# A change to a kernel

A Trainium2 kernel in raw Bass. Each change is traced through the code before it is run; then its result is given, and at the end why.

## The inputs

From the reference program:

~~~python
kernel_name = 'mk_xattn_ffn_d4_seqx_r8_39cdc7'
~~~

The reference program's inputs, by name, type and shape:

~~~text
x: float32 [8, 256, 128]
ctx_2048: float32 [8, 256, 256]
mask_BxS2_if0: int32 [8, 256]
mask_BxS2_fk1: float32 [8, 256]
L0_xattn_Wq: float32 [128, 1024]
L0_xattn_Wkv: float32 [256, 2048]
L0_xattn_null_kv: float32 [2, 64]
L0_xattn_Wout: float32 [1024, 128]
L0_xattn_ln_scale: float32 [128]
L0_xattn_ln_bias: float32 [128]
L0_ffn_W_r: float32 [128, 128]
L0_ffn_W_k: float32 [128, 128]
L0_ffn_W_v: float32 [128, 128]
L0_ffn_mu_r: float32 [128]
L0_ffn_mu_k: float32 [128]
L1_xattn_W_in: float32 [128, 128]
L1_xattn_b_in: float32 [128]
L1_xattn_g_res: float32 [128]
L1_xattn_g_init: float32 [256]
L1_ffn_weight: float32 [128, 128]
L1_ffn_aux_weight1: float32 [128, 128]
L1_ffn_aux_weight2: float32 [128, 128]
L1_ffn_bias: float32 [128]
L2_xattn_w_qkv: float32 [384, 128]
L2_xattn_w_proj: float32 [128, 128]
L2_xattn_b_proj: float32 [128]
L2_ffn_router_w: float32 [8, 128]
L2_ffn_w1_w: float32 [8, 512, 128]
L2_ffn_w1_b: float32 [8, 512]
L2_ffn_w2_w: float32 [8, 128, 512]
L2_ffn_w2_b: float32 [8, 128]
L2_ffn_wg_w: float32 [8, 512, 128]
L2_ffn_wg_b: float32 [8, 512]
L3_xattn_W_src: float32 [256, 256]
L3_xattn_b_src: float32 [256]
L3_xattn_W_tgt: float32 [128, 128]
L3_xattn_b_tgt: float32 [128]
L3_xattn_W_out: float32 [128, 256]
L3_xattn_b_out: float32 [128]
L3_ffn_router_w: float32 [128, 8]
L3_ffn_router_b: float32 [8]
L3_ffn_sw1: float32 [128, 256]
L3_ffn_sb1: float32 [256]
L3_ffn_sw2: float32 [256, 128]
L3_ffn_sb2: float32 [128]
L3_ffn_rw1: float32 [8, 128, 256]
L3_ffn_rb1: float32 [8, 256]
L3_ffn_rw2: float32 [8, 256, 128]
L3_ffn_rb2: float32 [8, 128]
~~~

## The kernel

This version passes the check below. Parts that the changes do not touch are left out, as marked.

~~~python
from contextlib import ExitStack
import numpy as np
import concourse.bass as bass
from concourse import mybir
F32 = mybir.dt.float32
F32R = mybir.dt.float32r
BF16 = mybir.dt.bfloat16
I32 = mybir.dt.int32
ALU = mybir.AluOpType
ACT = mybir.ActivationFunctionType
AX = mybir.AxisListType
P = 128
B, T, D = 8, 256, 128
CTX = 256
PAIRS = B // 2
TT = T // P
NT = 2 * TT
N = 2 * T
EPS = 1e-5
EPS_OUT = 1e-6
GH = 4
RING = 3
H0, D0 = 16, 64
H2, D2 = 16, 8
H3, D3 = 8, 16
NE = 8
F2 = 512
FT2 = F2 // P
F3 = 256
FT3 = F3 // P
E3 = NE + 1
NEG = -1.0e30
SLOT2, SLOT3 = 32, 64
MASKROW = 48
MROW = P - 1
class Attn:
    def __init__(self, name, groups_of_batch, halves, scale, srow):
        self.name, self.gpb, self.halves, self.scale, self.srow = name, groups_of_batch, halves, scale, srow
        self.groups = 2 * groups_of_batch
        self.items = GH * halves
        self.keys = 2 * P * halves
A0 = Attn("L0", H0 // GH, 1, float(D0) ** -0.5, D0)
A2 = Attn("L2", H2 // GH, 2, float(D2) ** -0.5, MROW)
A3 = Attn("L3", H3 // GH, 1, float(D3) ** -0.5, MROW)
def order(a):
    for q in range(2):
        yield "project", 0, q
        yield "take", 0, q
    for q in range(2):
        yield "split", 0, q
    yield "before", 0, 0
    yield from (("scores", 0, c) for c in range(GH))
    yield "project", 1, 0
    yield "take", 1, 0
    yield "turn", 0, 0
    yield "project", 1, 1
    yield "take", 1, 1
    for q in range(2):
        yield "split", 1, q
    late = []
    for u in range(a.groups):
        near, far = u + 1 < a.groups, u + 2 < a.groups
        for k in range(4):
            if near and k < 2:
                yield "scores", u + 1, 2 * k
            if far and k == 3:
                yield "project", u + 2, 1
            if near and k == 2:
                yield "turn", u + 1, 0
            for n in range(k * a.items // 4, (k + 1) * a.items // 4):
                yield "exp", u, n
                if n == k * a.items // 4:
                    if near and k < 2:
                        yield "scores", u + 1, 2 * k + 1
                    if far and k == 2:
                        yield "take", u + 2, 0
                if late and (late[0][0] != "values" or n % GH == 1):
                    yield late.pop(0)
                    if late and late[0][0] == "tail" and late[0][2] == 0:
                        yield late.pop(0)
                if n % GH == GH - 1:
                    late.append(("values", u, n // GH))
                    if n == a.items - 1 and u % a.gpb == a.gpb - 1:
                        late += [("tail", u // a.gpb, phase) for phase in range(3)]
            if far and k == 1:
                yield "project", u + 2, 0
            if far and k == 2:
                yield "split", u + 2, 0
            if far and k == 3:
                yield "take", u + 2, 1
                yield "split", u + 2, 1
    yield from late
EARLY = [("wq0", H0 * D0), ("ident", P), ("wk0", 2 * H0 * D0), ("wv0", 2 * H0 * D0),
         ("tri", 2 * T), ("decay", 2 * T), ("iota", T), ("srow", 2), ("nkcol", 1), ("esum", 4 * 32),
         ("nullv", H0 // 2 * P), ("wout0", H0 // 2 * D), ("sel0", H0 // 2 * P), ("wcT", D),
         ("a1", D), ("a2", D)]
LATE = [("wr", D), ("wk", D), ("wv", D), ("mu", 2), ("win", D), ("gres", 1),
        ("wq2", 4 * P), ("wk2", 4 * P), ("perm2", 4 * P), ("wv2", D), ("wp2", 2 * D), ("rt2", NE),
        ("bg2", NE * FT2), ("b12", NE * FT2), ("gb", 9), ("b2e", D), ("etri", NE * NE),
        ("wq3", 4 * P), ("wk3", 2 * 4 * P), ("bq3", 4), ("bk3", 4), ("msel", 4), ("wv3", 2 * D),
        ("wox3", D), ("wo3", 2 * D), ("rt3", NE), ("fw1", E3 * F3), ("fb1", E3 * FT3),
        ("fw2", E3 * FT3 * D), ("fb2", D)]
ROWS = [("nk", D0), ("ls0", D), ("lb0", D), ("ginit", D), ("bin", D), ("bff1", D), ("bp2", D),
        ("bv3", D), ("bo3", D), ("rb3", NE), ("sb2", D)]
SCRATCH = ("tri", "nullv", "wcT", "a1", "a2")
def signals():
    s = {}
    s.update(w_early=0, w_late=0, rows=0, pl=0, pre_dve=0, pre_pe=0, pre_act=0, pre_pool=0)
# ... lines 109 to 112 left out
    s.update(p_ss=1, p_rp=1, p_hp=1, p_eq=1, p_bd=1, p_bds=1, p_pb=1, p_g=1, p_dep=1, p_deps=1,
             p_pd=1, p_pds=1)
    for a in (A0, A2, A3):
        g, n = a.groups, a.name
        s.update({f"{n}proj": 2 * g, f"{n}score": 8 * g, f"{n}max": 8 * g, f"{n}mt": g, f"{n}mte": g,
                  f"{n}mrow": 16 * g, f"{n}st": a.items * g, f"{n}p": a.items * g,
                  f"{n}pv": a.halves * g})
    s.update(L0act=2 * 2 * A0.groups, L0qkr=2 * A0.groups, L0v=8, L0ve=8, L0o=A0.groups, L0oe=A0.groups,
             L0nul=2, L0pn=2, L0rr=2, L0r=8, L0rm=8, L0y=2, L0ys=2, L0yr=2, L0yx=2, L0init=1, xlb=1)
    s.update(f_a=1, f_r=1, f_k=1, f_rp=1, f_kp=1, f_th=1, f_kr=1, f_ka=1, f_v=1)
# ... lines 123 to 125 left out
    s.update(L3tm=2 * A3.groups, L3bp=2 * A3.groups,
             L3k=2 * A3.groups, L3q=GH * A3.groups, L3v=1, L3vt=1, L3ve=1, L3mask=1, L3xb=1)
    for n in ("L2", "L3"):
        s.update({f"{n}oe": 2, f"{n}tn": 2, f"{n}on": 2, f"{n}tb": 2, f"{n}ont": 2, f"{n}y": 2,
                  f"{n}yx": 2})
# ... lines 131 to 135 left out
    s.update(w_in0=64, w_in1=64, sb2x=1)
    return s
def program(nc, t, steps):
    sig = signals()
    sig.update(dve=steps[0], pool=steps[1])
    made = {}
    with ExitStack() as ctx:
        def sb(name, shape, dt=F32, where=None):
            return (where or ctx).enter_context(nc.sbuf_tensor(name + "_sb", shape, dt))
        S = {n: ctx.enter_context(nc.semaphore(n + "_sem")) for n in sig}
# ... lines 146 to 193 left out
        def region():
            return ExitStack()
# ... lines 196 to 227 left out
        bank = [ctx.enter_context(nc.psum_tensor(f"bank{i}", [P, 512], F32)) for i in range(8)]
        SB_, TB, OB, PJ, PX = bank[0:2], bank[2:4], bank[4:6], bank[6], bank[7]
        def turn(eng, it):
            base = {}
            for k in sorted({sig[n] for n in sig if sig[n]}):
                base[k] = eng.alloc_register(f"base{k}")
                eng.reg_alu(base[k], it, k, ALU.mult)
            return base, eng.alloc_register("count")
        def count(eng, regs, name, n=None, cut=False):
            base, value = regs
            n = sig[name] if n is None else n
            assert 0 < n <= sig[name], (name, n)
            eng.reg_add(value, base[sig[name]], n)
            if cut:
                eng.wait_ge(S[name], 1)
            return value
        def four(ap):
            return ap.rearrange("p (n d) -> p n d", n=NT)
        block = ctx.enter_context(nc.Block())
        def stack_row(a, u):
            if a is A0:
                return qk0[D0:D0 + 1, u % RING, :, 0, 0:T], mT[:, :]
            q = q2 if a is A2 else q3
            return q[MROW:MROW + 1, u % RING, :, :].bitcast(F32), mTr[:, :].bitcast(F32)
        @block.sync
        def _(sp):
            def load_pair(i, first):
                sp.dma_start(xin[:, :, :], t["x"][i].rearrange("p (n d) -> p n d", n=NT)).then_inc(S["x_in"], 16)
                sp.dma_start(ctxT[:, :, :, :], t["ctxT"][i].rearrange("p (k b j) -> p k b j", k=2, b=2)).then_inc(S["ctx_in"], 16)
                sp.dma_start(ctxN[:, :, :], t["ctxN"][i].rearrange("p (n d) -> p n d", n=NT)).then_inc(S["ctx_in"], 16)
                sp.dma_start(maskB[:, :], t["maskrow"][i].broadcast_to([P, N])).then_inc(S["ctx_in"], 16)
                sp.dma_start(maskC[:, :], t["maskcol"][i]).then_inc(S["ctx_in"], 16)
# ... lines 260 to 269 left out
                def at_cut(name, n=None):
                    return count(sp, regs, name, n, cut=True)
                def rows_of_maxima(a):
                    for u in range(a.groups):
                        sp.wait_ge(S[a.name + "mte"], at_cut(a.name + "mte", u + 1))
                        dst, src = stack_row(a, u)
                        sp.dma_start(dst, src).then_inc(S[a.name + "mrow"], 16)
                def expert(e):
                    if e >= 2:
                        sp.wait_ge(S["g_y"], at_cut("g_y", FT2 * (e - 1)))
                    sp.dma_start(stream[:, e % 2, :, :], t["experts"][e].rearrange("p (k f) -> p k f", k=3))\
                      .then_inc(S[f"w_in{e % 2}"], 16)
# ... lines 282 to 298 left out
        def _(pe):
# ... lines 300 to 315 left out
            with pe.Fori(0, PAIRS) as it:
                regs = turn(pe, it)
                def at(name, n=None):
                    return count(pe, regs, name, n)
                def norm_transposes(part):
                    for n in range(NT):
                        pe.wait_ge(S["xn"], at("xn", NT * part + n + 1))
                        m = pe.transpose(PX[:, n * P:(n + 1) * P], xn[:, n, :], ident[:, :])
                    m.then_inc(S["tr"], 1)
# ... lines 325 to 341 left out
                def depool_2():
                    pe.wait_ge(S["p_bds"], at("p_bds"))
                    for b in range(2):
                        for q in range(TT):
                            m = mm(SB_[1][:, b * T:(b + 1) * T], bds[:, b * TT + q, :], trib[:, q, :],
                                   start=(b == q == 0), stop=(q == 1), skip_group_check=True)
                    m.then_inc(S["p_pb"], 1)
                def depool_3():
                    pe.wait_ge(S["p_g"], at("p_g"))
                    pe.wait_ge(S["p_deps"], at("p_deps"))
                    for b in range(2):
                        for q in range(TT):
                            for s in range(TT):
                                m = mm(TB[1][:, (b * TT + q) * P:(b * TT + q + 1) * P],
                                       gsel[:, s, b, q * P:(q + 1) * P], dep[:, b * TT + s, :],
                                       start=(b == q == s == 0), stop=(s == 1), skip_group_check=True)
                    m.then_inc(S["p_pd"], 1)
                def project0(u, q):
                    b, pair = u // A0.gpb, 2 * (u % A0.gpb) + q
                    cols = slice(pair * P, (pair + 1) * P)
                    n = 2 * u + q
                    if n:
                        pe.wait_ge(S["L0act"], at("L0act", 2 * n))
                        pe.wait_ge(S["L0qkr"], at("L0qkr", n))
                    mm(PJ[:, 0:T], w["wq0"][:, cols], xnT[:, b * T:(b + 1) * T], start=True, stop=True)
                    for k in range(2):
                        m = mm(PJ[:, T:2 * T], w["wk0"][:, k * H0 * D0:][:, cols], ctxT[:, k, b, :],
                               start=(k == 0), stop=(k == 1), skip_group_check=True)
                    m.then_inc(S["L0proj"], 1)
                def project2(u, q):
                    b, s = u // A2.gpb, u % A2.gpb
                    if 2 * u + q:
                        pe.wait_ge(S["L2k"], at("L2k", u)) if q == 0 else pe.wait_ge(S["L2q"], at("L2q", GH * (u + 1)))
                    sl = slice(s * P, (s + 1) * P)
                    if q == 0:
                        m = mm(PJ[:, 0:T], w["wq2"][:, sl], xnT[:, b * T:(b + 1) * T], start=True, stop=True)
                    else:
                        mm(PJ[:, 0:T], w["perm2"][:, sl], ctxT[:, 0, b, :], start=True, stop=True)
                        m = mm(PJ[:, T:2 * T], w["wk2"][:, sl], xnT[:, b * T:(b + 1) * T],
                               start=True, stop=True, skip_group_check=True)
                    m.then_inc(S["L2proj"], 1)
                def project3(u, q):
                    b, s = u // A3.gpb, 2 * (u % A3.gpb) + q
                    n = 2 * u + q
                    if n:
                        pe.wait_ge(S["L3tm"], at("L3tm", n))
                    mm(PJ[:, 0:T], w["wq3"][:, s * P:(s + 1) * P], xnT[:, b * T:(b + 1) * T], start=True, stop=True)
                    for k in range(2):
                        m = mm(PJ[:, T:2 * T], w["wk3"][:, (k * 4 + s) * P:(k * 4 + s + 1) * P], ctxT[:, k, b, :],
                               start=(k == 0), stop=(k == 1), skip_group_check=True)
                    m.then_inc(S["L3proj"], 1)
                def scores(a, u, c):
                    for i in range(TT):
                        n = 8 * u + TT * c + i
                        if n >= 2:
                            pe.wait_ge(S[a.name + "max"], at(a.name + "max", n - 1))
                        dst = SB_[n % 2]
                        if a is A0:
                            if i == 0 and c % 2 == 0:
                                pe.wait_ge(S["L0qkr"], at("L0qkr", 2 * u + c // 2 + 1))
                            rows = slice(D0 * (c % 2), D0 * (c % 2 + 1))
                            m = mm(dst[:, 0:T + 2], qkr0[rows, u % 2, c // 2, 0, i * P:(i + 1) * P],
                                   qkr0[rows, u % 2, c // 2, 1, :],
                                   start=True, stop=True)
                        elif a is A2:
                            if i == 0 and c == 0:
                                pe.wait_ge(S["L2q"], at("L2q", GH * (u + 1)))
                                pe.wait_ge(S["L2k"], at("L2k", u + 1))
                            m = mm(dst[:, :], q2[0:MROW, u % RING, c, i * P:(i + 1) * P], k2[0:MROW, u % RING, :],
                                   start=True, stop=True)
                        else:
                            if i == 0 and c % 2 == 0:
                                pe.wait_ge(S["L3q"], at("L3q", 2 * (2 * u + c // 2 + 1)))
                                pe.wait_ge(S["L3k"], at("L3k", 2 * u + c // 2 + 1))
                            m = mm(dst[:, 0:T], q3[0:MROW, u % RING, c, i * P:(i + 1) * P],
                                   k3[0:MROW, u % RING, c // 2, :], start=True, stop=True)
                        m.then_inc(S[a.name + "score"], 1)
                def turn_maxima(a, u):
                    pe.wait_ge(S[a.name + "max"], at(a.name + "max", 8 * (u + 1)))
                    if u:
                        pe.wait_ge(S[a.name + "mte"], at(a.name + "mte", u))
                    if a is A0 and u == a.gpb + 1:
                        pe.wait_ge(S["L0yx"], at("L0yx", 1))
                    for i in range(TT):
                        src = nmS[:, u // a.gpb, i, u % a.gpb:P:32] if a is A0 else nm[:, u % 2, i, :]
                        m = pe.transpose(PX[0:GH, i * P:(i + 1) * P], src, ident[:, :])
                    m.then_inc(S[a.name + "mt"], 1)
                def scores_T(a, u, h, c):
                    n = a.items * u + GH * h + c
                    if n >= 2:
                        pe.wait_ge(S[a.name + "p"], at(a.name + "p", n - 1))
                    if h == c == 0:
                        pe.wait_ge(S[a.name + "mrow"], at(a.name + "mrow", 16 * (u + 1)))
                    dst = TB[n % 2]
                    for j in range(2):
                        key = slice((2 * h + j) * P, (2 * h + j + 1) * P)
                        if a is A0:
                            k, q = qk0[0:D0 + 1, u % RING, c, 1, key], qk0[0:D0 + 1, u % RING, c, 0, 0:T]
                        elif a is A2:
                            k, q = k2[:, u % RING, key], q2[:, u % RING, c, :]
                        else:
                            k, q = k3[:, u % RING, c // 2, key], q3[:, u % RING, c, :]
                        m = mm(dst[:, j * T:(j + 1) * T], k, q, start=(j == 0), stop=(j == 1), skip_group_check=True)
                    m.then_inc(S[a.name + "st"], 1)
                def values(a, u, h):
                    pe.wait_ge(S[a.name + "p"], at(a.name + "p", a.items * u + GH * (h + 1)))
                    b, g = u // a.gpb, u % a.gpb
                    buf = (a.halves * u + h) % 2
                    if a is A0:
                        if u:
                            pe.wait_ge(S["L0oe"], at("L0oe", u))
# ... lines 453 to 460 left out
                        m.then_inc(S["L0o"], 1)
                        if b and g == 0:
                            pe.wait_ge(S["L0rm"], at("L0rm", 4))
                        for j in range(2):
                            for c in range(GH):
                                m = mm(OB[1][32 * c:32 * c + 32, 0:T], w["esum"][:, g * 32:(g + 1) * 32],
                                       pbuf[:, buf, c, j * T:(j + 1) * T],
                                       start=(g == j == 0), stop=(g == a.gpb - 1 and j == 1), skip_group_check=True)
                        m.then_inc(S["L0pv"], 1)
                        return
                    if b and g == h == 0:
                        pe.wait_ge(S[a.name + "oe"], at(a.name + "oe", 1))
                    vv = v2 if a is A2 else v3
                    of_set = H2 // (2 * GH) if a is A2 else 1
                    s, first = g // of_set, g % of_set == 0
                    for j in range(2):
                        for c in range(GH):
                            m = mm(OB[0][32 * c:32 * c + 32, s * T:(s + 1) * T], vv[:, b, 2 * h + j, GH * g + c, :],
                                   pbuf[:, buf, c, j * T:(j + 1) * T], start=(first and h == j == 0),
                                   stop=(g % of_set == of_set - 1 and h == a.halves - 1 and j == 1),
                                   skip_group_check=True)
                    m.then_inc(S[a.name + "pv"], 1)
                def finish0(b):
                    pe.wait_ge(S["L0mte"], at("L0mte", A0.gpb * (b + 1) if b else A0.gpb + 1))
                    mm(PX[:, 0:T], wn0[:, :], xnT[:, b * T:(b + 1) * T], start=True, stop=False, skip_group_check=True)
                    for i in range(TT):
                        m = mm(PX[:, i * P:(i + 1) * P], nmS[:, b, i, :], ident[:, :], start=False, stop=(i == 1),
                               skip_group_check=True)
                    m.then_inc(S["L0nul"], 1)
                    pe.wait_ge(S["L0rr"], at("L0rr", b + 1))
                    for q in range(4):
                        dst = PX if q % 2 == 0 else OB[1]
                        if q >= 2:
                            pe.wait_ge(S["L0rm"], at("L0rm", 4 * b + q - 1))
                        for k in range(2):
                            m = mm(dst[:, k * T:(k + 1) * T], w["sel0"][:, (2 * q + k) * P:(2 * q + k + 1) * P],
                                   rr[:, :], start=(k == 0), stop=(k == 1), skip_group_check=True)
                        m.then_inc(S["L0r"], 1)
                    pe.wait_ge(S["L0rm"], at("L0rm", 4 * b + 4))
                    for i in range(TT):
                        for q in range(H0 // 2):
                            mm(PX[:, i * P:(i + 1) * P], oT0[:, q, i * P:(i + 1) * P], w["wout0"][:, q * D:(q + 1) * D],
                               start=(i == q == 0), stop=False, skip_group_check=True)
                        m = mm(PX[:, i * P:(i + 1) * P], pn[:, i * P:(i + 1) * P], nvw[:, :], start=False, stop=True,
                               skip_group_check=True)
                    m.then_inc(S["L0y"], 1)
                def finish(a, b, phase):
                    n = a.name
                    if phase == 0:
                        pe.wait_ge(S[n + "oe"], at(n + "oe", b + 1))
                        if b:
# ... lines 512 to 516 left out
                        m.then_inc(S[n + "tn"], 1)
                    elif phase == 1:
                        pe.wait_ge(S[n + "on"], at(n + "on", b + 1))
                        for k in range(NT):
                            m = pe.transpose(OB[1][:, k * P:(k + 1) * P], on[:, k, :], ident[:, :])
                        m.then_inc(S[n + "tb"], 1)
                    else:
                        pe.wait_ge(S[n + "ont"], at(n + "ont", b + 1))
                        wo = w["wp2"] if a is A2 else w["wo3"]
                        for i in range(TT):
                            dst = OB[1][:, i * P:(i + 1) * P]
# ... lines 528 to 533 left out
                        m.then_inc(S[n + "y"], 1)
                def attention(a, project, before, tail):
                    for step, u, n in order(a):
                        if step == "project":
                            project(u, n)
                        elif step == "scores":
                            scores(a, u, n)
                        elif step == "before":
                            before()
                        elif step == "turn":
                            turn_maxima(a, u)
                        elif step == "exp":
                            scores_T(a, u, n // GH, n % GH)
                        elif step == "values":
                            values(a, u, n)
                        elif step == "tail":
                            tail(u, n)
                def values0():
                    n = 0
                    for b in range(2):
# ... lines 554 to 564 left out
                def values2():
                    for n in range(NT):
                        m = mm(TB[0][:, n * P:(n + 1) * P], xnT[:, n * P:(n + 1) * P], w["wv2"][:, :],
                               start=(n == 0), stop=True, skip_group_check=True)
                    m.then_inc(S["L2v"], 1)
                    pe.wait_ge(S["L2ve"], at("L2ve", 4))
                    pe.wait_ge(S["L2ext"], at("L2ext"))
                def values3():
                    for n in range(NT):
                        for k in range(2):
                            m = mm(TB[0][:, n * P:(n + 1) * P], ctxT[:, k, n // TT, (n % TT) * P:(n % TT + 1) * P],
                                   w["wv3"][:, k * D:(k + 1) * D], start=(n == k == 0), stop=(k == 1),
                                   skip_group_check=True)
                    m.then_inc(S["L3v"], 1)
                    pe.wait_ge(S["L3ve"], at("L3ve"))
                def tokens_by(lhs, wgt, dst, name):
                    for n in range(NT):
                        m = mm(dst[:, n * P:(n + 1) * P], lhs[:, n * P:(n + 1) * P], wgt, start=(n == 0), stop=True,
                               skip_group_check=True)
                    m.then_inc(S[name], 1)
                def route(part, n, rt_):
                    pe.wait_ge(S["xT"], at("xT", part + 1))
                    for k in range(NT):
                        m = mm(PJ[:, k * NE:(k + 1) * NE], xnT[:, k * P:(k + 1) * P], rt_[:, :], start=(k == 0),
                               stop=True, skip_group_check=True)
                    m.then_inc(S[n + "lg"], 1)
                def gate_bias(n, b2):
                    pe.wait_ge(S[n + "gate"], at(n + "gate"))
                    for k in range(NT):
                        m = pe.transpose(PX[0:NE, k * P:(k + 1) * P], gates[:, k, :], ident[:, :])
                    m.then_inc(S[n + "gt"], 1)
                    pe.wait_ge(S[n + "gts"], at(n + "gts"))
                    for k in range(NT):
                        m = mm(PJ[:, k * P:(k + 1) * P], gT[:, k * P:(k + 1) * P], b2, start=(k == 0), stop=True,
                               skip_group_check=True)
                    m.then_inc(S[n + "bias"], 1)
                depool_1()
                norm_transposes(0)
                depool_2()
                pe.wait_ge(S["xT"], at("xT", 1))
                pe.wait_ge(S["L0init"], at("L0init"))
                depool_3()
                pe.wait_ge(S["p_pds"], at("p_pds"))
                attention(A0, project0, values0, lambda b, phase: finish0(b) if phase == 0 else None)
                norm_transposes(1)
                pe.wait_ge(S["w_late"], 16 * len(LATE))
                pe.wait_ge(S["f_k"], at("f_k"))
                mm(TB[0][:, :], w["wk"][:, :], xk, start=True, stop=True).then_inc(S["f_kp"], 1)
                pe.wait_ge(S["f_r"], at("f_r"))
                tokens_by(xr, w["wr"][:, :], SB_[0], "f_rp")
                pe.wait_ge(S["f_ka"], at("f_ka"))
                tokens_by(ka, w["wv"][:, :], SB_[1], "f_v")
                norm_transposes(2)
                pe.wait_ge(S["xT"], at("xT", 3))
                pe.wait_ge(S["L1w"], at("L1w"))
                tokens_by(xnT, win[:, :], SB_[0], "L1y")
                norm_transposes(3)
                pe.wait_ge(S["xT"], at("xT", 4))
                tokens_by(xnT, wc[:, :], SB_[1], "L1fy")
                norm_transposes(4)
                pe.wait_ge(S["xT"], at("xT", 5))
                pe.wait_ge(S["L2init"], at("L2init"))
                attention(A2, project2, values2, lambda b, phase: finish(A2, b, phase))
                norm_transposes(5)
                route(5, "L2", w["rt2"])
                def expert_out2(n):
                    e, f = n // FT2, n % FT2
                    pe.wait_ge(S["g_h"], at("g_h", n + 1))
                    if f == 0 and e >= 2:
                        pe.wait_ge(S["g_ty"], at("g_ty", e - 1))
                    for k in range(NT):
                        m = mm(OB[e % 2][:, k * P:(k + 1) * P], hb[:, n % 3, k * P:(k + 1) * P],
                               stream[:, e % 2, 2, f * P:(f + 1) * P], start=(f == 0 and k == 0), stop=(f == FT2 - 1),
                               skip_group_check=True)
                    m.then_inc(S["g_y"], 1)
# ... lines 640 to 662 left out
                def expert_out3(n):
                    e, f = n // FT3, n % FT3
                    pe.wait_ge(S["h_h"], at("h_h", n + 1))
                    if f == 0 and e >= 2:
                        pe.wait_ge(S["h_ty"], at("h_ty", e - 1))
                    for k in range(NT):
                        m = mm(OB[e % 2][:, k * P:(k + 1) * P], hb[:, n % 3, k * P:(k + 1) * P],
                               w["fw2"][:, n * D:(n + 1) * D], start=(f == 0 and k == 0), stop=(f == FT3 - 1),
                               skip_group_check=True)
                    m.then_inc(S["h_y"], 1)
# ... lines 673 to 683 left out
        def _(act):
# ... lines 685 to 687 left out
            with act.Fori(0, PAIRS) as it:
                regs = turn(act, it)
                def at(name, n=None):
                    return count(act, regs, name, n)
                def norm_out(part):
                    act.wait_ge(S["tr"], at("tr", part + 1))
                    f(xnT[:, :], PX[:, :], ACT.Copy).then_inc(S["xT"], 1)
                def turned(a, u):
                    act.wait_ge(S[a.name + "mt"], at(a.name + "mt", u + 1))
                    if u:
                        act.wait_ge(S[a.name + "mrow"], at(a.name + "mrow", 16 * u))
                    f((mT if a is A0 else mTr)[:, :], PX[0:GH, 0:T], ACT.Copy).then_inc(S[a.name + "mte"], 1)
                def exps(a, u, n):
                    k = a.items * u + n
                    act.wait_ge(S[a.name + "st"], at(a.name + "st", k + 1))
                    j = a.halves * u + n // GH
                    if n % GH == 0 and j >= 2:
                        act.wait_ge(S[a.name + "pv"], at(a.name + "pv", j - 1))
                    f(pbuf[:, j % 2, n % GH, :], TB[k % 2][:, :], ACT.Exp, scale=a.scale).then_inc(S[a.name + "p"], 1)
                def take0(u, q):
                    n = 2 * u + q
                    act.wait_ge(S["L0proj"], at("L0proj", n + 1))
                    if u >= RING:
                        act.wait_ge(S["L0st"], at("L0st", A0.items * (u - RING + 1)))
                    for c in range(2):
                        f(qk0[0:D0, u % RING, 2 * q + c, :, 0:T],
                          PJ[64 * c:64 * c + 64, :].rearrange("p (k t) -> p k t", k=2), ACT.Copy)\
                            .then_inc(S["L0act"], 1)
                def take2(u, q):
                    gb = w["gb"]
                    n = 2 * u + q
                    act.wait_ge(S["L2proj"], at("L2proj", n + 1))
                    if n >= 2:
                        act.wait_ge(S["L2q"], at("L2q", GH * u)) if q == 0 else act.wait_ge(S["L2k"], at("L2k", u))
                    if q == 0:
                        f(bpart[0][:, 0:T], PJ[:, 0:T], ACT.Copy, scale=gb[:, 0:1]).then_inc(S["L2bp"], 1)
                    else:
                        f(bpart[1][:, :], PJ[:, :], ACT.Identity, scale=gb[:, 2:3], bias=gb[:, 8:9])\
                            .then_inc(S["L2bp"], 1)
                def take3(u, q):
                    gb = w["gb"]
                    n = 2 * u + q
                    masked = (tmp, tmp2)[n % 2]
                    act.wait_ge(S["L3tm"], at("L3tm", n + 1))
                    if n >= 2:
                        act.wait_ge(S["L3k"], at("L3k", n - 1))
                    f(bpart[n % 2][:, 0:T], masked[:, 0:T], ACT.Copy, scale=gb[:, 4:5])
                    f(bpart[n % 2][:, T:2 * T], masked[:, T:2 * T], ACT.Copy, scale=gb[:, 6:7])\
                        .then_inc(S["L3bp"], 1)
                def attention(a, take, before, tail):
                    for step, u, n in order(a):
                        if step == "take":
                            take(u, n)
                        elif step == "before":
                            before()
                        elif step == "turn":
                            turned(a, u)
                        elif step == "exp":
                            exps(a, u, n)
                        elif step == "tail":
                            tail(u, n)
                def v0_out():
                    for n in range(0, 8, 2):
                        act.wait_ge(S["L0v"], at("L0v", n + 1))
                        b, j, h = n // 4, n // 2 % 2, n % 2
                        if n:
                            act.wait_ge(S["L0ve"], at("L0ve", n))
                        f(v0[:, b, j, h * 512:(h + 1) * 512], TB[n % 2][:, :], ACT.Copy).then_inc(S["L0ve"], 1)
                def v2_out():
                    act.wait_ge(S["L2v"], at("L2v"))
                    for b in range(2):
                        for k in range(2):
                            dst = v2[:, b, 2:4, :, 9 * k:9 * k + D2].rearrange("p j (s k c) d -> p j s k c d", s=2, k=2)[:, :, :, k]
                            src = TB[0][:, b * T:(b + 1) * T].rearrange("p (j s k c d) -> p j s k c d", j=2, s=2, k=2, c=4)[:, :, :, k]
                            f(dst.rearrange("p j s c d -> p (j s) c d"), src.rearrange("p j s c d -> p (j s) c d"),
                              ACT.Copy).then_inc(S["L2ve"], 1)
                def tail0(b, phase):
                    if phase:
                        return
                    act.wait_ge(S["L0nul"], at("L0nul", b + 1))
                    if b:
                        act.wait_ge(S["L0y"], at("L0y", b))
                    f(pn[:, :], PX[:, 0:T], ACT.Exp, scale=A0.scale).then_inc(S["L0pn"], 1)
                def tail(a):
                    n = a.name
                    def run(b, phase):
                        if phase == 0:
                            act.wait_ge(S[n + "pv"], at(n + "pv", a.halves * a.gpb * (b + 1)))
                            f(oe, OB[0][:, :], ACT.Copy).then_inc(S[n + "oe"], 1)
                        if phase == 1:
                            act.wait_ge(S[n + "tb"], at(n + "tb", b + 1))
                            f(ont, four(OB[1][:, :]), ACT.Copy).then_inc(S[n + "ont"], 1)
                    return run
                act.wait_ge(S["ctx_in"], at("ctx_in"))
                for n, unused in enumerate((xnT[:, 0:CTX], xnT[:, CTX:2 * CTX], pn[:, :], rr[:, :])):
# ... lines 783 to 787 left out
                f(dep, four(TB[0][:, :]), ACT.Copy).then_inc(S["p_deps"], 1)
                attention(A0, take0, v0_out, tail0)
                norm_out(1)
                act.wait_ge(S["f_kp"], at("f_kp"))
# ... lines 792 to 798 left out
                norm_out(4)
                attention(A2, take2, v2_out, tail(A2))
                norm_out(5)
                def route(n):
                    act.wait_ge(S[n + "dl"], at(n + "dl"))
                    f(ex[:, :, :], lg[:, :, :], ACT.Exp).then_inc(S[n + "ex"], 1)
                def gates_out(n):
                    act.wait_ge(S[n + "gt"], at(n + "gt"))
                    f(gT[:, :], PX[0:NE, :], ACT.Copy).then_inc(S[n + "gts"], 1)
                route("L2")
                for n in range(NE * FT2):
                    act.wait_ge(S["g_zg"], at("g_zg", n + 1))
# ... lines 811 to 827 left out
        def _(dve):
# ... lines 829 to 859 left out
            with dve.Fori(0, PAIRS) as it:
                regs = turn(dve, it)
                def at_cut(name, n=None):
                    return count(dve, regs, name, n, cut=True)
                def at(name, n=None):
                    return count(dve, regs, name, n)
                def mark(ins):
                    made["dve"] += 1
                    ins.then_inc(S["dve"], 1)
                    return made["dve"]
                def after(k):
                    dve.wait_ge(S["dve"], at_cut("dve", k))
                def link(ins):
                    after(mark(ins))
                def norm(part, src):
                    for n in range(NT):
                        k = mark(v.bn_stats(st6[:, n, :], src[:, n, :]))
                    after(k)
                    for n in range(NT):
                        m = v.bn_aggr(mv[:, n, :], st6[:, n, :])
                    m.then_inc(S["mv"], 1)
                    dve.wait_ge(S["rs"], at("rs", part + 1))
                    for n in range(NT):
                        v.tensor_scalar(xn[:, n, :], src[:, n, :], mv[:, n, 0:1], rs[:, n:n + 1], ALU.subtract,
                                        ALU.mult).then_inc(S["xn"], 1)
                    dve.wait_ge(S["xn"], at_cut("xn", NT * (part + 1)))
# ... lines 886 to 899 left out
                def round0(u, q):
                    n = 2 * u + q
                    dve.wait_ge(S["L0act"], at("L0act", 2 * (n + 1)))
                    if n == 0:
                        dve.wait_ge(S["L0init"], at("L0init"))
                    if u >= 2:
                        dve.wait_ge(S["L0score"], at("L0score", 8 * (u - 1)))
                    v.tensor_copy(qkr0[:, u % 2, q, :, 0:T], PJ[:, :].rearrange("p (k t) -> p k t", k=2))\
                        .then_inc(S["L0qkr"], 1)
                def q_low(q_, c, rows, x_, scale, high, signal):
                    v.scalar_tensor_tensor(q_[rows, c, :], x_[rows, 0:T], scale[rows, :], high[rows, 0:T].bitcast(F32),
                                           ALU.mult, ALU.add).then_inc(S[signal], 1)
                def split2(u, q):
                    gb = w["gb"]
                    dve.wait_ge(S["L2bp"], at("L2bp", 2 * u + q + 1))
                    if u >= RING:
                        dve.wait_ge(S["L2st"], at("L2st", A2.items * (u - RING + 1)))
                    if q == 0:
                        for c in range(GH):
                            q_low(q2[:, u % RING], c, slice(SLOT2 * c, SLOT2 * (c + 1)), PJ, gb[:, 1:2], bpart[0], "L2q")
                    else:
                        v.scalar_tensor_tensor(k2[:, u % RING, :], PJ[:, :], gb[:, 3:4], bpart[1][:, :].bitcast(F32),
                                               ALU.mult, ALU.add).then_inc(S["L2k"], 1)
                def mask3(u, q):
                    b, n = u // A3.gpb, 2 * u + q
                    s = 2 * (u % A3.gpb) + q
                    masked = (tmp, tmp2)[n % 2]
                    dve.wait_ge(S["L3proj"], at("L3proj", n + 1))
                    if n >= 2:
                        dve.wait_ge(S["L3q"], at("L3q", 2 * n - 2))
                    v.scalar_tensor_tensor(masked[:, 0:T], PJ[:, 0:T], w["bq3"][:, s:s + 1], mqk[:, b, 0, :], ALU.add,
                                           ALU.mult)
                    v.scalar_tensor_tensor(masked[:, T:2 * T], PJ[:, T:2 * T], w["bk3"][:, s:s + 1], mqk[:, b, 1, :],
                                           ALU.add, ALU.mult).then_inc(S["L3tm"], 1)
                def split3(u, q):
# ... lines 935 to 938 left out
                    if u >= RING:
                        dve.wait_ge(S["L3st"], at("L3st", A3.items * (u - RING + 1)))
                    v.scalar_tensor_tensor(k3[:, u % RING, q, :], masked[:, T:2 * T], gb[:, 7:8],
                                           bpart[n % 2][:, T:2 * T].bitcast(F32), ALU.mult, ALU.add)\
                        .then_inc(S["L3k"], 1)
                    for c in range(2):
                        q_low(q3[:, u % RING], 2 * q + c, slice(SLOT3 * c, SLOT3 * (c + 1)), masked, gb[:, 5:6],
                              bpart[n % 2], "L3q")
                def attention(a, take, split, before, out, tail):
                    for step, u, n in order(a):
                        if step == "take":
                            take(u, n)
                        elif step == "split":
                            split(u, n)
                        elif step == "scores":
                            maxima(a, u, n)
                        elif step == "before":
                            before()
                        elif step == "values":
                            out(u)
                        elif step == "tail":
                            tail(u, n)
                def v0_out():
                    for n in range(1, 8, 2):
                        dve.wait_ge(S["L0v"], at("L0v", n + 1))
                        dve.wait_ge(S["L0ve"], at("L0ve", n))
                        b, j, h = n // 4, n // 2 % 2, n % 2
                        v.tensor_copy(v0[:, b, j, h * 512:(h + 1) * 512], TB[n % 2][:, :]).then_inc(S["L0ve"], 1)
                def out0(u):
                    dve.wait_ge(S["L0o"], at("L0o", u + 1))
                    if u == A0.gpb:
                        dve.wait_ge(S["L0y"], at("L0y", 1))
                    g = u % A0.gpb
                    v.tensor_copy(oT0[:, 2 * g:2 * g + 2, :], OB[0][:, :].rearrange("p (k t) -> p k t", k=2))\
                        .then_inc(S["L0oe"], 1)
                def tail0(b, phase):
                    if phase:
                        return
                    dve.wait_ge(S["L0pn"], at("L0pn", b + 1))
                    dve.wait_ge(S["L0pv"], at("L0pv", A0.gpb * (b + 1)))
                    if b:
                        dve.wait_ge(S["L0r"], at("L0r", 4 * b))
                    link(v.tensor_tensor(rr[:, :], OB[1][:, 0:T], pn[:, :], ALU.add))
                    link(v.reciprocal(rr[:, :], rr[:, :]))
                    v.tensor_tensor(pn[:, :], pn[:, :], rr[:, :], ALU.mult).then_inc(S["L0rr"], 1)
                    dve.wait_ge(S["L0oe"], at("L0oe", A0.gpb * (b + 1)))
                    for q in range(4):
                        dve.wait_ge(S["L0r"], at("L0r", 4 * b + q + 1))
                        src = PX if q % 2 == 0 else OB[1]
                        o = oT0[:, 2 * q:2 * q + 2, :]
                        v.tensor_tensor(o, src[:, :].rearrange("p (k t) -> p k t", k=2), o, ALU.mult)\
                            .then_inc(S["L0rm"], 1)
                    dve.wait_ge(S["L0y"], at("L0y", b + 1))
                    for i in range(TT):
                        k = mark(v.bn_stats(st6[:, i, :], PX[:, i * P:(i + 1) * P]))
                    after(k)
                    for i in range(TT):
                        m = v.bn_aggr(mv[:, i, :], st6[:, i, :])
                    m.then_inc(S["L0ys"], 1)
                    dve.wait_ge(S["L0yr"], at("L0yr", b + 1))
                    for i in range(TT):
                        xt = x[:, b * TT + i, :]
                        link(v.tensor_scalar(xt, PX[:, i * P:(i + 1) * P], mv[:, i, 0:1], rs[:, i:i + 1], ALU.subtract,
                                             ALU.mult))
                        link(v.tensor_tensor(xt, xt, r["ls0"][:, :], ALU.mult))
                        m = v.tensor_tensor(xt, xt, xb[:, b * TT + i, :], ALU.add)
                    m.then_inc(S["L0yx"], 1)
                def tail(a):
                    n = a.name
                    def output(b):
                        dve.wait_ge(S[n + "y"], at(n + "y", b + 1))
                        if b == 0:
                            dve.wait_ge(S[n + "xb"], at(n + "xb"))
                        xs = x[:, b * TT:(b + 1) * TT, :]
                        m = v.tensor_tensor(xs, OB[1][:, 0:T].rearrange("p (i d) -> p i d", i=TT),
                                            xb[:, b * TT:(b + 1) * TT, :], ALU.add)
                        m.then_inc(S[n + "yx"], 1)
                    def run(b, phase):
                        if phase == 1:
                            return
                        if phase == 2:
                            output(b)
                            return
# ... lines 1022 to 1035 left out
                def v3_out():
                    dve.wait_ge(S["L3v"], at("L3v"))
                    v.tensor_tensor(gl[:, 0, :].rearrange("p (n d) -> p n d", n=NT), four(TB[0][:, :]),
                                    r["bv3"][:, None, :].broadcast_to([P, NT, D]), ALU.add).then_inc(S["L3vt"], 1)
                    dve.wait_ge(S["ctx_in"], at("ctx_in"))
                    dve.wait_ge(S["L2init"], at("L2init"))
                    dve.wait_ge(S["L3vt"], at_cut("L3vt"))
                    for n in range(NT):
                        m = v.tensor_scalar(v3[:, n // TT, n % TT, :, 0:D3],
                                            gl[:, 0, n * D:(n + 1) * D].rearrange("p (h d) -> p h d", h=H3),
                                            maskC[:, n:n + 1], None, ALU.mult)
                    m.then_inc(S["L3ve"], 1)
# ... lines 1048 to 1125 left out
                def weigh(n, e, bank_, sem_y, y_n, sem_ty, sem_acc, gated=True):
                    dve.wait_ge(S[sem_y], at(sem_y, y_n))
                    if e >= 2:
                        dve.wait_ge(S[sem_acc], at(sem_acc, e - 1))
                    dst = (tmp, tmp2)[e % 2]
                    if gated:
                        m = v.tensor_tensor(four(dst[:, :]), four(bank_[:, :]),
                                            gates[:, :, e:e + 1].broadcast_to([P, NT, D]), ALU.mult)
                    else:
                        m = v.tensor_copy(dst[:, :], bank_[:, :])
                    m.then_inc(S[sem_ty], 1)
# ... lines 1137 to 1167 left out
        def _(pool):
            g = nc.gpsimd
            made["pool"] = 0
            def bcast(row):
                return row[:, None, :].broadcast_to([P, NT, D])
            def pads0(behind):
                g.memset(qk0[0:D0, :, :, 0, T:T + 2], 0.0)
                for k in range(RING):
                    g.tensor_copy(qk0[0:D0, k, :, 1, T:T + 2], w["nkcol"][0:D0, :, None].broadcast_to([D0, GH, 2]))
                for k in range(2):
                    m = g.tensor_copy(qkr0[:, k, :, 1, T:T + 2], w["nkcol"][:, :, None].broadcast_to([P, 2, 2]))
                behind(m)
                g.memset(qk0[D0:D0 + 1, :, :, 1, :], 1.0).then_inc(S["L0init"], 1)
# ... lines 1181 to 1183 left out
            def first(ins):
                ins.then_inc(S["pre_pool"], 1)
                pool.wait_ge(S["pre_pool"], 1)
# ... lines 1187 to 1190 left out
            with pool.Fori(0, PAIRS) as it:
                regs = turn(pool, it)
                def at(name, n=None):
                    return count(pool, regs, name, n, cut=True)
                def link(ins):
                    made["pool"] += 1
                    ins.then_inc(S["pool"], 1)
                    pool.wait_ge(S["pool"], at("pool", made["pool"]))
                def inv_std(src, dst, scale, eps, signal, k=1):
                    n = dst.shape[1]
                    link(g.tensor_scalar(rt[:, 0:n], src, scale, eps, ALU.mult, ALU.add))
                    g.tensor_tensor(dst, rt[:, 0:n], half[:, 0:n], ALU.pow).then_inc(S[signal], 1)
                    pool.wait_ge(S[signal], at(signal, k))
                def norm(part, scale=1.0, eps=EPS):
                    pool.wait_ge(S["mv"], at("mv", part + 1))
                    inv_std(mv[:, :, 1], rs[:, :], scale, eps, "rs", part + 1)
                def tail0(b):
                    pool.wait_ge(S["L0ys"], at("L0ys", b + 1))
                    inv_std(mv[:, 0:TT, 1], rs[:, 0:TT], 1.0, EPS_OUT, "L0yr", b + 1)
# ... lines 1210 to 1304 left out
    step = 1e-3
# ... lines 1306 to 1353 left out
        at = 32 * cc + 9 * (u % 2)
# ... lines 1355 to 1392 left out
        at = 32 * (h % GH)
# ... lines 1394 to 1419 left out
STEPS = (83, 20)
def kernel(**inputs):
    import concourse.bacc as bacc
    from concourse.bass_utils import run_bass_kernel_spmd
    nc = bacc.Bacc("TRN2", target_bir_lowering=False, num_devices=1)
    arrays, t = {}, {}
    for name, a in layouts(inputs).items():
        arrays["in_" + name] = a
        t[name] = nc.dram_tensor("in_" + name, a.shape, mybir.dt.from_np(a.dtype), kind="ExternalInput").ap()
    t["out"] = nc.dram_tensor("out_0", (PAIRS, P, NT * D), F32, kind="ExternalOutput").ap()
    program(nc, t, STEPS)
    got = run_bass_kernel_spmd(nc, [arrays], core_ids=[0]).results[0]["out_0"]
    return got.reshape(PAIRS, P, 2, TT, D).transpose(0, 2, 3, 1, 4).reshape(B, T, D)
~~~

## The check

Each version is built for the chip and then run in the instruction-level simulator with its race detector on. The run must end, and the outputs must be finite and agree with the reference within bounds. A version can fail by a data race, a semaphore race, a deadlock, NaN or inf, wrong values, a read of memory that it has not written, or a refusal by the build. The simulator fills memory that was never written with NaN and refuses most reads of bytes that still belong to an earlier tile.

## Change 1, to the kernel above

~~~diff
--- before.py
+++ after.py
@@ -37,6 +37,7 @@
     def __init__(self, name, groups_of_batch, halves, scale, srow):
         self.name, self.gpb, self.halves, self.scale, self.srow = name, groups_of_batch, halves, scale, srow
         self.groups = 2 * groups_of_batch
+        self.phases = 1 if name == "L0" else 3
         self.items = GH * halves
         self.keys = 2 * P * halves
 A0 = Attn("L0", H0 // GH, 1, float(D0) ** -0.5, D0)
@@ -60,36 +61,33 @@
     late = []
     for u in range(a.groups):
         near, far = u + 1 < a.groups, u + 2 < a.groups
-        for k in range(4):
-            if near and k < 2:
-                yield "scores", u + 1, 2 * k
-            if far and k == 3:
-                yield "project", u + 2, 1
-            if near and k == 2:
-                yield "turn", u + 1, 0
-            for n in range(k * a.items // 4, (k + 1) * a.items // 4):
+        for step in STEPS_OF[a.name].split():
+            kind, n = step[:-1], int(step[-1])
+            if kind == "exp":
                 yield "exp", u, n
-                if n == k * a.items // 4:
-                    if near and k < 2:
-                        yield "scores", u + 1, 2 * k + 1
-                    if far and k == 2:
-                        yield "take", u + 2, 0
-                if late and (late[0][0] != "values" or n % GH == 1):
-                    yield late.pop(0)
-                    if late and late[0][0] == "tail" and late[0][2] == 0:
-                        yield late.pop(0)
                 if n % GH == GH - 1:
                     late.append(("values", u, n // GH))
                     if n == a.items - 1 and u % a.gpb == a.gpb - 1:
-                        late += [("tail", u // a.gpb, phase) for phase in range(3)]
-            if far and k == 1:
-                yield "project", u + 2, 0
-            if far and k == 2:
-                yield "split", u + 2, 0
-            if far and k == 3:
-                yield "take", u + 2, 1
-                yield "split", u + 2, 1
+                        late += [("tail", u // a.gpb, phase) for phase in range(a.phases)]
+            elif kind == "values":
+                if late and late[0][0] == "values":
+                    yield late.pop(0)
+            elif kind == "tail":
+                if late and late[0][0] == "tail":
+                    yield late.pop(0)
+            elif kind in ("scores", "turn"):
+                if near:
+                    yield kind, u + 1, n
+            elif far:
+                yield kind, u + 2, n
     yield from late
+STEPS_OF = {
+    "L0": "scores0 exp0 scores1 exp1 scores2 scores3 project0 take0 exp2 project1 take1 turn0 values0 tail0 exp3",
+    "L2": "scores0 exp0 scores1 project0 take0 exp1 values0 tail0 split0 exp2 tail0 scores2 exp3 tail0 scores3 project1 take1 "
+          "exp4 exp5 values0 turn0 exp6 split1 exp7",
+    "L3": "scores0 exp0 scores1 project0 take0 scores2 exp1 scores3 tail0 split0 project1 take1 turn0 exp2 tail0 "
+          "values0 tail0 exp3 split1",
+}
 EARLY = [("wq0", H0 * D0), ("ident", P), ("wk0", 2 * H0 * D0), ("wv0", 2 * H0 * D0),
          ("tri", 2 * T), ("decay", 2 * T), ("iota", T), ("srow", 2), ("nkcol", 1), ("esum", 4 * 32),
          ("nullv", H0 // 2 * P), ("wout0", H0 // 2 * D), ("sel0", H0 // 2 * P), ("wcT", D),
@@ -420,7 +418,7 @@
                     pe.wait_ge(S[a.name + "max"], at(a.name + "max", 8 * (u + 1)))
                     if u:
                         pe.wait_ge(S[a.name + "mte"], at(a.name + "mte", u))
-                    if a is A0 and u == a.gpb + 1:
+                    if a is A0 and u == a.gpb + 2:
                         pe.wait_ge(S["L0yx"], at("L0yx", 1))
                     for i in range(TT):
                         src = nmS[:, u // a.gpb, i, u % a.gpb:P:32] if a is A0 else nm[:, u % 2, i, :]
@@ -481,7 +479,7 @@
                                    skip_group_check=True)
                     m.then_inc(S[a.name + "pv"], 1)
                 def finish0(b):
-                    pe.wait_ge(S["L0mte"], at("L0mte", A0.gpb * (b + 1) if b else A0.gpb + 1))
+                    pe.wait_ge(S["L0mte"], at("L0mte", A0.gpb * (b + 1) if b else A0.gpb + 2))
                     mm(PX[:, 0:T], wn0[:, :], xnT[:, b * T:(b + 1) * T], start=True, stop=False, skip_group_check=True)
                     for i in range(TT):
                         m = mm(PX[:, i * P:(i + 1) * P], nmS[:, b, i, :], ident[:, :], start=False, stop=(i == 1),
@@ -605,7 +603,7 @@
                 pe.wait_ge(S["L0init"], at("L0init"))
                 depool_3()
                 pe.wait_ge(S["p_pds"], at("p_pds"))
-                attention(A0, project0, values0, lambda b, phase: finish0(b) if phase == 0 else None)
+                attention(A0, project0, values0, lambda b, phase: finish0(b))
                 norm_transposes(1)
                 pe.wait_ge(S["w_late"], 16 * len(LATE))
                 pe.wait_ge(S["f_k"], at("f_k"))
@@ -762,8 +760,6 @@
                             f(dst.rearrange("p j s c d -> p (j s) c d"), src.rearrange("p j s c d -> p (j s) c d"),
                               ACT.Copy).then_inc(S["L2ve"], 1)
                 def tail0(b, phase):
-                    if phase:
-                        return
                     act.wait_ge(S["L0nul"], at("L0nul", b + 1))
                     if b:
                         act.wait_ge(S["L0y"], at("L0y", b))
@@ -972,8 +968,6 @@
                     v.tensor_copy(oT0[:, 2 * g:2 * g + 2, :], OB[0][:, :].rearrange("p (k t) -> p k t", k=2))\
                         .then_inc(S["L0oe"], 1)
                 def tail0(b, phase):
-                    if phase:
-                        return
                     dve.wait_ge(S["L0pn"], at("L0pn", b + 1))
                     dve.wait_ge(S["L0pv"], at("L0pv", A0.gpb * (b + 1)))
                     if b:
~~~

### Trace

1. The hunks in order.
 - `Attn` gains `phases`: 1 for L0, 3 for L2 and L3.
 - `order` reads its loop body from `STEPS_OF`. This moves scores (SB_), scores_T and exp (TB, pbuf), project and take (PJ, bpart, qk0), split, turn (PX, mT/mTr), values (OB) and tail.
 - `turn_maxima` waits for L0yx at u == gpb+2 = 6 instead of 5.
 - `finish0(0)` waits L0mte 6 instead of 5.
 - The PE lambda and the ACT and DVE `tail0` lose their phase filter.

2. Is each step still issued the right number of times? L2 lists scores0-3, exp0-7, project, take and split 0 and 1, and turn0. L3 lists scores0-3, exp0-3, both projects, takes and splits, and turn0. L0 lists scores0-3, exp0-3, both projects and takes, and turn0, but no split. `near` and `far` still gate them. The L0 tail now comes once per batch, so dropping the filters changes no count, and DVE `link` counts stay at the same `STEPS`.

3. Does L0 need split? `round0` raises L0qkr, on which `project0` and `scores` wait. The DVE call that binds `round0` to take or split is left out. Under take, order is complete; under split, L0qkr would stop at 4. The printed lines do not decide it. `round0(u, q)` takes PJ over as `mask3` does. The risk stays open.

4. L0 by hand, u=0. `late` is empty, so values0 and tail0 yield nothing; exp3 appends values(0). u=1: after exp2, project, take and turn(2), values(1-1=0) is issued, then exp3. Values(u-1) waits L0p 4u, and those exps were issued in trip u-1. Exp(u,0) waits L0pv u-1, meaning values through u-2, issued in trip u-1. No cycle forms over pbuf.

5. L0 ring. take0(u+2,q) waits L0st 4u, every scores_T through group u-1, issued by PE in the previous trip; slot (u+2)%3 = (u-1)%3 is therefore free. `round0` at u+2 waits L0score 8(u+1), groups 0..u, all issued earlier. Slot u%2 of qkr0 is free. PE project0(u+2,0), n=2u+4, waits L0act 4u+8 and L0qkr 2u+4, both from trip u-1. DVE reaches the take only after maxima(u+1,0..3), and PE issues all four scores before project0. This closes.

6. L0 tail, u=4. Before the trip `late` = values(3), tail 0. PE order: turn(5), values(3), finish0(0), scores_T(4,3). turn(5) raises L0mt to 6; ACT runs turned(5) before its tail0, and its mrow wait is 16*5, fed by SP from mte 5. So L0mte 6 can arrive, and finish0's first PX write lies after ACT's read of turn 5. The old value 5 would have left that read open; 6 closes it.

7. finish0(0) chain: L0nul, ACT L0pn, DVE (L0pv 4 from values(3)) L0rr, PE L0r, DVE L0rm, PE L0y, DVE L0ys, Pool L0yr, DVE L0yx. Nothing in it needs an instruction issued later on one of these queues. The next PX writer is turn(6) in trip 5, and it waits `L0yx` 1 under the new `a.gpb + 2`. Does any PX write fall between? Trip 4 has none after finish0 and trip 5's first is turn(6). Closed.

8. OB in L0. values(4) comes in trip 5, waits L0oe 4 (out0(3), issued in trip 4 before DVE's tail) and L0rm 4 before rewriting OB[1]. out0(4) waits L0y 1 before overwriting oT0. finish0(1) runs after the loop with L0mte 8, from turn(7) in trip 6. pn is guarded by L0y 1, rr by L0r 4.

9. The maxima row. SP writes qk0 row D0, slot u%3, after L0mte u+1. ACT turned(u) is issued in trip u-1 after exp(u-1,2), which had waited for L0st well past group u-3. The old readers of the slot are finished.

10. L2, 8 groups, 8 items. values(u,0) is issued after exp5 and values(u,1) after exp1 of the next trip. exp(u,4), j=2u+1, waits L2pv 2u, which values(u-1,1) supplies before exp2; exp(u,0) waits 2u-1, supplied by values(u-1,0). At u=4 the sequence is values(3,1), tail 0, exp2, tail 1, scores2, exp3 (values(4,0) appended behind tail 2), tail 2. values0 after exp5 then finds values(4,0) at the head. It waits L2oe 1, already raised by ACT's tail 0.

11. L2 projections. project(u+2,0) waits L2k u+2, raised by split(u+1,1), issued at the end of trip u-1. ACT take0 waits L2q 4(u+2), also older. split(u+2,0) waits L2st 8u, groups through u-1. project(u+2,1) waits L2q 4(u+3), from split(u+2,0), which DVE issues before maxima(u+1,2). PE issues only scores0 and scores1 before it is needed, matching DVE's queue. split1 stays behind turn and exp6, but PJ is next overwritten by project0 in the next trip, which waits L2k. Middle trip and u=5 (last far) behave alike; u=7 skips near and far.

12. L2 turn(u+1) follows scores3 and waits L2max 8(u+2); scores_T(u+1,0,0) waits its mrow. DVE's phase 2 waits for L2y before maxima 3, while PE issues finish phase 2 before scores3. No cycle.

13. L3, 4 groups. u=1: values(0), exp3 appends values(1) and three tails. u=2: the first two tail0 slots see values at the head and yield nothing; values0 gives values(1), the last tail0 gives phase 0; values(2) is appended. u=3: phase 1 after scores3's slot, phase 2 after exp2, then values(2), which waits L3oe 1. After the loop: values(3), three phases. exp(3,0) waits L3pv 2, values(1) in trip 2. Closed.

14. L3 take and split. In trips 0 and 1 DVE runs mask(n), split(n), mask(n+1), split(n+1); PE waits L3tm n before the next PJ write. mask3 waits L3q 2n-2, and take3's L3tm n+1 carries that wait over bpart. scores(u+1,2) needs split(u+1,1), issued at the end of trip u-1 or in the prologue.

15. Phase 0's destination in `finish` is left out. Turn(3) now precedes phase 0 in L3, where before it followed. In the passing order turn(3) had no wait for the DVE reader of phase 0, which speaks for a bank other than PX; values also stay out of OB[1] there. Full proof rests on unseen lines.

16. New name lookup: `STEPS_OF` is a module global read only when the generator runs, after its definition. No new operand or memory appears.

17. Weighing. No printed wait is cut off from its increment. The riskiest new access is finish0(0)'s PX write after turn(5), closed by `A0.gpb + 2` on L0mte, paired with turn(6)'s L0yx wait. Residual doubt lies in `round0`'s binding and the hidden parts of finish. The forecast is a pass.

Verdict before the run: it passes the check (chance of passing: 82 in 100).

### Result

The version passed the check.

## Why change 1 passed

A near version deadlocked:

~~~text
DeadlockException: Deadlock detected!
simulate(): machine quiescent with 15 timeline(s) still parked — deadlock:
  Core 0: PE waits for ACT, ACT waits for PE.
  The program has branches, so an instruction said to be still to come may never run.
  Core 0: PE is stuck at I-1022 (Matmult, kernel.py:441): L0p_sem (Sem138) is 24 and must be >= 25. ACT I-3125 (Activation, kernel.py:703) adds 1 on each pass of its loop, and ACT is stuck in that loop at I-3308; 31 more instructions would add to it.
[cut]
~~~

From that version to this one:

~~~diff
--- before.py
+++ after.py
@@ -38,4 +38,5 @@
         self.name, self.gpb, self.halves, self.scale, self.srow = name, groups_of_batch, halves, scale, srow
         self.groups = 2 * groups_of_batch
+        self.phases = 1 if name == "L0" else 3
         self.items = GH * halves
         self.keys = 2 * P * halves
@@ -68,5 +69,5 @@
                     late.append(("values", u, n // GH))
                     if n == a.items - 1 and u % a.gpb == a.gpb - 1:
-                        late += [("tail", u // a.gpb, phase) for phase in range(3)]
+                        late += [("tail", u // a.gpb, phase) for phase in range(a.phases)]
             elif kind == "values":
                 if late and late[0][0] == "values":
@@ -83,6 +84,6 @@
 STEPS_OF = {
     "L0": "scores0 exp0 scores1 exp1 scores2 scores3 project0 take0 exp2 project1 take1 turn0 values0 tail0 exp3",
-    "L2": "scores0 exp0 scores1 project0 take0 exp1 values0 tail0 split0 exp2 scores2 exp3 tail0 scores3 project1 take1 "
-          "exp4 exp5 values0 tail0 turn0 exp6 split1 exp7",
+    "L2": "scores0 exp0 scores1 project0 take0 exp1 values0 tail0 split0 exp2 tail0 scores2 exp3 tail0 scores3 project1 take1 "
+          "exp4 exp5 values0 turn0 exp6 split1 exp7",
     "L3": "scores0 exp0 scores1 project0 take0 scores2 exp1 scores3 tail0 split0 project1 take1 turn0 exp2 tail0 "
           "values0 tail0 exp3 split1",
@@ -603,5 +604,5 @@
                 depool_3()
                 pe.wait_ge(S["p_pds"], at("p_pds"))
-                attention(A0, project0, values0, lambda b, phase: finish0(b) if phase == 0 else None)
+                attention(A0, project0, values0, lambda b, phase: finish0(b))
                 norm_transposes(1)
                 pe.wait_ge(S["w_late"], 16 * len(LATE))
@@ -760,6 +761,4 @@
                               ACT.Copy).then_inc(S["L2ve"], 1)
                 def tail0(b, phase):
-                    if phase:
-                        return
                     act.wait_ge(S["L0nul"], at("L0nul", b + 1))
                     if b:
@@ -970,6 +969,4 @@
                         .then_inc(S["L0oe"], 1)
                 def tail0(b, phase):
-                    if phase:
-                        return
                     dve.wait_ge(S["L0pn"], at("L0pn", b + 1))
                     dve.wait_ge(S["L0pv"], at("L0pv", A0.gpb * (b + 1)))
~~~

The change could most easily break in the queue `late` of L0, because its trip has one `values0` and one `tail0` slot. The code rule is that `exps` waits for `L0pv` j-1 before reusing `pbuf`, so values(4) must be issued before exp(6,0) can run.

The near version queued three tail phases. Trip 4 issues values(3) and phase 0. In trips 5 and 6 a tail phase is at the head, so `values0` yields nothing and `tail0` takes phases 1 and 2, which L0 treats as empty. values(4) is then due only in trip 7. ACT's exp(6,0) needs `L0pv` 5 and only 4 values were issued, so `L0p` stays at 4*6 = 24. PE issues scores_T 24 and 25, and at 26 it waits for `L0p` 25. This is the message's "is 24 and must be >= 25". The ACT wait at I-3308 is not named; it is likely this one.

Here `self.phases = 1 if name == "L0" else 3` and `range(a.phases)` leave values(4) at the head after trip 4. Trip 5 issues it, before exp(6,0). The original kernel was protected because its loop could pop `late` after every exp and took tails without the `n % GH == 1` condition.

The trace in hindsight. The forecast was right. Step 4's `L0pv` count, with step 8's "values(4) comes in trip 5", closes the decisive wait, though neither step ties it to `phases`, and step 17 names another place as riskiest.

Step 11 is false where it says "PE issues only scores0 and scores1 before it is needed": `L2q` is needed at project1, and PE issues all four scores before that. The order still holds, since split0 precedes maxima 2.

Steps 3 and 15 rested on left-out lines, and step 14's order assumed that `mask3` is bound to take. The pass settles in the simulator that `round0`'s calls suffice and that phase 0 after turn(3) meets no race there; it settles nothing about the chip.

To carry over. When an issue order is rewritten as fixed slots that pop a shared queue, count the entries pushed against the slots per trip, empty phases included, and check that each buffer's releasing step is issued before the wait that needs it.
